# A change to a kernel

A Trainium2 kernel in raw Bass. Each change is traced through the code before it is run; then its result is given, and at the end why.

## The inputs

The reference program's inputs, by name, type and shape:

~~~text
L0_attn_x: float32 [4, 512, 512]
L0_attn_wq: float32 [2048, 512]
L0_attn_wk: float32 [512, 512]
L0_attn_wv: float32 [512, 512]
L0_attn_wo: float32 [512, 2048]
L0_attn_q_norm_w: float32 [2048]
L0_attn_k_norm_w: float32 [512]
L0_ffn_gate_w: float32 [1408, 512]
L0_ffn_up_w: float32 [1408, 512]
L0_ffn_down_w: float32 [512, 1408]
L0_ffn_gate_s: float32 [1408]
L0_ffn_up_s: float32 [1408]
L0_ffn_down_s: float32 [512]
~~~

## The kernel

This version passes the check below. Parts that the changes do not touch are left out, as marked.

~~~python
from contextlib import ExitStack
import concourse.bass as bass
import numpy as np
from concourse import mybir
F32 = mybir.dt.float32
F32R = mybir.dt.float32r
F16 = mybir.dt.float16
ACT = mybir.ActivationFunctionType
ALU = mybir.AluOpType
P = 128
B, T, D = 4, 512, 512
H, G, HD = 32, 8, 64
REP = H // G
WINDOW = 256
INTER = 1408
KC = D // P
TT = T // P
QC, KVC = H * HD // P, G * HD // P
WQKV = (H + 2 * G) * HD
NB = WINDOW // P + 1
WIN = NB * P
IC = INTER // P
RMS_EPS, LN_EPS = 1e-6, 1e-5
BIG = 1e30
VSCALE = 1024.0
NGEMM = QC + KVC + TT
NSQ = QC + KVC - 2
WBLOCKS = WQKV // T
UNITS = 2 * TT * REP
LAG = TT + 1
STEP = 6
START = 2
RING = 4
PIECE = 3
DMA = 16
RATIO = 2.0 ** (-8.0 / H)
TINY = 1e-30
CONSTANTS = 6
def projection_schedule():
    k0, q = QC, iter(range(QC))
    order = [("gemm", n) for n in range(k0 + 2)] + [("root", 0)]
    for n, count in zip(range(k0 + 2, NGEMM), (3, 3, 3, 3, 2, 2)):
        order += [("norm", next(q)) for _ in range(count)] + [("gemm", n)]
        if n == k0 + KVC + 1:
            order.append(("root", 1))
    return order + [("norm", f) for f in range(QC, QC + KVC)]
def feed_forward_pieces():
    return [(kind, c, min(PIECE, IC - c)) for c in range(0, IC, PIECE) for kind in ("gate", "up", "down")]
SCHEDULE = projection_schedule()
PIECES = feed_forward_pieces()
def attention_loops(eng, attend):
    attend(0)
    with eng.Fori(1, LAG) as n:
# ... lines 54 to 61 left out
def at_least(eng, sem, value):
    if isinstance(value, int) and value <= 0:
        return
    eng.wait_ge(sem, value)
def part_products(a_hi, a_lo, b_hi, b_lo):
    return ((a_hi, b_hi), (a_lo, b_hi), (a_hi, b_lo))
def window(i):
    first = max(0, i - NB + 1)
    return first, i - first + 1, (first - i + NB - 1) * P
def qk_stores(b, f):
    per_q, per_k = 2 * DMA, 4 * DMA
    in_batch = per_q * (f // 2) if f < QC else per_q * (QC // 2) + per_k * ((f - QC) // 2)
    return (per_q * (QC // 2) + per_k * (KVC // 2)) * b + in_batch
def sandwich_layer(nc, x, wqT, wkT, wvT, woT, q_norm, k_norm, gateT, upT, downT, gate_s, up_s, down_s, out):
    x_t = x.rearrange("b (i p) d -> b p i d", p=P)
    out_t = out.rearrange("b (i p) d -> b p i d", p=P)
    x_flat = x.rearrange("b (i p) d -> (b i) p d", p=P)
    q_scr = nc.dram_tensor("q_scr", [B * H, HD, 2, T], F32, kind="Internal").ap()
    k_scr = nc.dram_tensor("k_scr", [B * G, HD, 2, 2, T], F32, kind="Internal").ap()
    v_scr = nc.dram_tensor("v_scr", [B * G, P, TT, 2 * HD], F16, kind="Internal").ap()
    o_scr = nc.dram_tensor("o_scr", [B * TT, TT, P, 2 * REP * HD], F32, kind="Internal").ap()
    vn_scr = nc.dram_tensor("vn_scr", [P, G * HD], F32, kind="Internal").ap()
    z_scr = nc.dram_tensor("z_scr", [B * TT, P, D], F32, kind="Internal").ap()
    with ExitStack() as ctx:
        def sb(scope, name, shape, dt=F32):
            return scope.enter_context(nc.sbuf_tensor(name, shape, dt))
        def sem(name):
            return ctx.enter_context(nc.semaphore(name))
        def sems(names):
            return [sem(name) for name in names.split()]
        bank = [ctx.enter_context(nc.psum_tensor(f"bank{i}", [P, 512], F32)) for i in range(8)]
# ... lines 93 to 99 left out
        eps_rms = sb(ctx, "eps_rms", [P, 1])
        eps_tiny = sb(ctx, "eps_tiny", [P, 1])
        warm = sb(ctx, "warm", [P, 1])
        with ExitStack() as s1:
            w_hi = sb(s1, "w_hi", [P, KC, WQKV], F32R)
            w_lo = sb(s1, "w_lo", [P, KC, WQKV], F32R)
            w_stage = sb(s1, "w_stage", [P, 2, KC, T])
            xT_hi = sb(s1, "xT_hi", [P, KC, T], F32R)
            xT_lo = sb(s1, "xT_lo", [P, KC, T], F32R)
            x_in = sb(s1, "x_in", [P, TT, D])
            raw = sb(s1, "raw", [P, QC + KVC, T])
            square = sb(s1, "square", [P, 2, T])
            sum_sq = sb(s1, "sum_sq", [P, 2, T])
            inv_rms = sb(s1, "inv_rms", [P, 2, T])
            qk_hi = sb(s1, "qk_hi", [P, 2, T], F32R)
            qk_lo = sb(s1, "qk_lo", [P, 2, T], F32R)
            v_out = sb(s1, "v_out", [P, G, 2, HD], F16)
            qn_raw = sb(s1, "qn_raw", [P, QC])
            norm_w = sb(s1, "norm_w", [P, QC + KVC])
        with ExitStack() as s2:
            wo_hi = sb(s2, "wo_hi", [P, QC, D], F32R)
            wo_lo = sb(s2, "wo_lo", [P, QC, D], F32R)
            wo_stage = sb(s2, "wo_stage", [P, 2, D])
            q_st = sb(s2, "q_st", [P, 2, REP, T], F32R)
            k_st = sb(s2, "k_st", [P, 2, 2, T], F32R)
            v_st = sb(s2, "v_st", [P, 2, TT, 2 * HD], F16)
            dist = sb(s2, "dist", [P, WIN])
            slopes = sb(s2, "slopes", [P, H + 4 * REP])
            v_norm = sb(s2, "v_norm", [P, G + 2, HD])
            bias = sb(s2, "bias", [P, 2, REP, WIN])
            u_sb = sb(s2, "u_sb", [P, RING, WIN])
            low = sb(s2, "low", [P, RING])
            p_sb = sb(s2, "p_sb", [P, RING, WIN])
# ... lines 133 to 143 left out
            x_res = sb(s2, "x_res", [P, D])
            y_n = sb(s2, "y_n", [P, D])
            z_out = sb(s2, "z_out", [P, D])
        with ExitStack() as s4:
            gu_hi = sb(s4, "gu_hi", [P, KC, 2, INTER], F32R)
            gu_lo = sb(s4, "gu_lo", [P, KC, 2, INTER], F32R)
            dn_hi = sb(s4, "dn_hi", [P, IC, D], F32R)
# ... lines 151 to 164 left out
        const_ready, x_loaded, norm_loaded, norm_ready, vn_stored = sems(
            "const_ready x_loaded norm_loaded norm_ready vn_stored")
# ... lines 167 to 169 left out
        ln_stats, ln_moments, ln_var, ln_rstd, ln_done = sems("ln_stats ln_moments ln_var ln_rstd ln_done")
        xT_psum, xT_hi_ready, xT_ready, gemm_done = sems("xT_psum xT_hi_ready xT_ready gemm_done")
        raw_ready, sq_ready, acc_ready, ssq_psum, root_ready, inv_ready = sems(
            "raw_ready sq_ready acc_ready ssq_psum root_ready inv_ready")
        scaled, qk_hi_ready, qk_ready, v_hi_ready, v_ready, v_stored = sems(
            "scaled qk_hi_ready qk_ready v_hi_ready v_ready v_stored")
        qk_stored = sems("qk_stored0 qk_stored1")
        held = sem("held")
        heads_loaded, o_stored, wo_loaded = sems("heads_loaded0 heads_loaded1"), sems("o_stored0 o_stored1"), sems("wo_loaded0 wo_loaded1")
        dist_ready, bias_ready, vn_loaded = sems("dist_ready bias_ready vn_loaded")
        s_psum, u_ready, p_ready, pT_psum, pT_hi_ready, pT_ready, pv_done = sems(
            "s_psum u_ready p_ready pT_psum pT_hi_ready pT_ready pv_done")
        inv_sum_ready, o_low_ready, o_raw_ready, o_mid_ready, o_ready = sems(
            "inv_sum_ready o_low_ready o_raw_ready o_mid_ready o_ready")
        wo_hi_ready, wo_ready, tile_loaded, res1_loaded, oT_psum, oT_hi_ready, oT_ready, oT_used = sems(
            "wo_hi_ready wo_ready tile_loaded res1_loaded oT_psum oT_hi_ready oT_ready oT_used")
# ... lines 186 to 203 left out
        def hold(eng):
            eng.sem_inc(held, 1)
        @block.sync
        def _(sp):
# ... lines 208 to 217 left out
            def project(b, last=False):
                if not last:
                    sp.wait_ge(xT_psum, KC * b + KC)
                    sp.dma_start(x_in[:], x_t[bass.ds(b + 1, 1)].rearrange("a p i d -> p (a i) d")).then_inc(x_loaded, DMA)
                for kind, n in SCHEDULE:
                    if kind == "gemm" and n == QC and isinstance(b, int) and b == 0:
                        sp.wait_ge(v_norm_ready, 1)
                        sp.dma_start(vn_scr, raw[:, QC + KVC - 1]).then_inc(vn_stored, DMA)
                    if kind == "gemm" and n >= QC + KVC:
                        i = n - QC - KVC
                        sp.wait_ge(v_ready, TT * b + i + 1)
                        sp.dma_start(v_scr[bass.ds(b * G, G), :, i].rearrange("g p n -> p g n"),
                                     v_out[:].rearrange("p g t d -> p g (t d)")).then_inc(v_stored, DMA)
                    if kind == "norm":
                        sp.wait_ge(qk_ready, (QC + KVC) * b + n + 1)
                        for part, tile in enumerate((qk_hi, qk_lo)):
                            src = tile[:, n % 2].bitcast(F32)
                            if n < QC:
                                sp.dma_start(q_scr[bass.ds(b * H + 2 * n, 2), :, part].rearrange("h d n -> (h d) n"), src).then_inc(qk_stored[n % 2], DMA)
                            else:
                                for copy in range(2):
                                    sp.dma_start(k_scr[bass.ds(b * G + 2 * (n - QC), 2), :, copy, part].rearrange("h d n -> (h d) n"), src).then_inc(qk_stored[n % 2], DMA)
            project(0)
            with sp.Fori(1, B - 1) as b:
                project(b)
            project(B - 1, last=True)
            def stage1_stored(eng):
                for s in range(2):
                    eng.wait_ge(qk_stored[s], qk_stores(B, 0))
                eng.wait_ge(v_stored, DMA * B * TT)
                eng.wait_ge(vn_stored, DMA)
            stage1_stored(sp)
            def load_heads(n, s):
                at_least(sp, pv_done, UNITS * (n - 1) + UNITS // 2 * (s + 1))
                g = 2 * n + s
                sp.dma_start(k_st[:, s].bitcast(F32),
                             k_scr[bass.ds(g, 1)].rearrange("a d c t n -> (a d c) t n")).then_inc(heads_loaded[s], DMA)
                sp.dma_start(q_st[:, s].bitcast(F32),
                             q_scr[bass.ds(g * REP, REP)].rearrange("h d t n -> (d t) h n")).then_inc(heads_loaded[s], DMA)
                sp.dma_start(v_st[:, s],
                             v_scr[bass.ds(g, 1)].rearrange("a p i n -> (a p) i n")).then_inc(heads_loaded[s], DMA)
            def store_o(n, s, tiles):
                for i in tiles:
                    sp.wait_ge(o_ready, 2 * TT * n + TT * s + i + 1)
                    sp.dma_start(o_scr[bass.ds(n, 1), i, :, s * REP * HD:(s + 1) * REP * HD].rearrange("a p c -> (a p) c"),
                                 o_out[:, i % 2].rearrange("p r d -> p (r d)")).then_inc(o_stored[i % 2], DMA)
# ... lines 264 to 266 left out
            def load_residual(t):
                at_least(sp, z_ready, t)
                sp.dma_start(x_res[:], x_flat[bass.ds(t, 1)].rearrange("a p d -> (a p) d")).then_inc(res1_loaded, DMA)
            def store_z(t):
                sp.wait_ge(z_ready, t + 1)
                sp.dma_start(z_scr[bass.ds(t, 1)].rearrange("a p d -> (a p) d"), z_out[:]).then_inc(z_stored, DMA)
            def attend(n, tile=None):
                load_heads(n, 0)
                if tile is not None:
                    for k in range(2):
                        sp.wait_ge(o_stored[k], DMA * (4 * (n - 1) + 2 - k))
                    hold(sp)
                    load_o(*tile)
                store_o(n - 1, 0, [TT - 1])
                store_o(n - 1, 1, range(TT - 1))
                load_heads(n, 1)
                store_o(n - 1, 1, [TT - 1])
                store_o(n, 0, [0])
                if tile is not None:
                    t = TT * tile[0] + tile[1]
                    if not isinstance(t, int):
                        store_z(t - 1)
                    load_residual(t)
                store_o(n, 0, range(1, TT - 1))
            load_heads(0, 0)
            load_heads(0, 1)
            sp.dma_start(v_norm[:, 0:G].rearrange("p g d -> p (g d)"), vn_scr).then_inc(vn_loaded, DMA)
            sp.dma_start(v_norm[:, G:G + 2].rearrange("p g d -> p (g d)"), vn_scr[:, 0:2 * HD]).then_inc(vn_loaded, DMA)
            for i in range(TT):
                for c in range(QC // TT * i, QC // TT * (i + 1)):
                    at_least(sp, wo_ready, c - 1)
                    sp.dma_start(wo_stage[:, c % 2], woT[P * c:P * c + P, :]).then_inc(wo_loaded[c % 2], DMA)
                if i < TT - 1:
                    store_o(0, 0, [i])
            with sp.Fori(1, LAG) as n:
                attend(n)
            attend(LAG, (0, 0))
            with sp.Fori(1, TT) as i:
                attend(LAG + i, (0, i))
# ... lines 306 to 351 left out
        def _(pool):
# ... lines 353 to 358 left out
            nc.gpsimd.affine_select(out=ident[:], in_=ident[:], compare_op=ALU.not_equal, fill=1.0, base=0,
                                    pattern=[[-1, P]], channel_multiplier=1).then_inc(const_ready, 1)
            def inverse_root(count, var_ready, value, done):
                pool.wait_ge(var_ready, value)
                nc.gpsimd.tensor_tensor(out=rstd[:, 0:count], in0=var_eps[:, 0:count], in1=minus_half[:, 0:count],
                                        op=ALU.pow).then_inc(done, 1)
            with pool.Fori(0, B) as b:
                inverse_root(TT, ln_var, b + 1, ln_rstd)
            for s in range(2):
                pool.wait_ge(qk_stored[s], qk_stores(B, 0))
            pool.wait_ge(v_stored, DMA * B * TT)
            nc.gpsimd.iota(dist[:], pattern=[[-1, WIN]], base=WINDOW, channel_multiplier=1,
                           allow_small_or_imprecise_dtypes=True).then_inc(dist_ready, 1)
            for h in range(H + 4 * REP):
                nc.gpsimd.memset(slopes[:, h:h + 1], float(np.float32(RATIO ** (h % H)))).then_inc(dist_ready, 1)
            pool.wait_ge(dist_ready, 1 + H + 4 * REP)
            nc.gpsimd.affine_select(out=dist[:], in_=dist[:], compare_op=ALU.is_ge, fill=BIG, base=WINDOW,
                                    pattern=[[-1, WIN]], channel_multiplier=1).then_inc(dist_ready, 1)
            pool.wait_ge(dist_ready, 2 + H + 4 * REP)
            nc.gpsimd.affine_select(out=dist[:], in_=dist[:], compare_op=ALU.is_ge, fill=BIG, base=0,
                                    pattern=[[1, WIN]], channel_multiplier=-1).then_inc(dist_ready, 1)
            pool.wait_ge(dist_ready, 3 + H + 4 * REP)
            def make_bias(n, q, s):
                at_least(pool, u_ready, UNITS * (n - 1) + UNITS // 2 * (s + 1))
                hold(pool)
                nc.gpsimd.tensor_tensor(out=bias[:, s], in0=dist[:].unsqueeze(1).broadcast_to([P, REP, WIN]),
                                        in1=slopes[:, bass.ds(2 * REP * q + REP * s, REP)].unsqueeze(2).broadcast_to([P, REP, WIN]),
                                        op=ALU.mult).then_inc(bias_ready, 1)
            def finish_o(n, q, s, i):
                a = 2 * TT * n + TT * s + i
                pool.wait_ge(inv_sum_ready, a + 1)
                pool.wait_ge(o_raw_ready, a + 1)
                at_least(pool, o_ready, a)
                nc.gpsimd.tensor_tensor(out=o_mid[:], in0=o_raw[:, i % 2],
                                        in1=inv_sum[:, i % 2].unsqueeze(2).broadcast_to([P, REP, HD]),
                                        op=ALU.mult).then_inc(o_mid_ready, 1)
                pool.wait_ge(o_mid_ready, a + 1)
                at_least(pool, o_stored[i % 2], DMA * (TT * n + TT // 2 * s + i // 2))
                hold(pool)
                nc.gpsimd.tensor_tensor(out=o_out[:, i % 2], in0=o_mid[:],
                                        in1=v_norm[:, bass.ds(2 * q + s, 1)].broadcast_to([P, REP, HD]),
                                        op=ALU.mult).then_inc(o_ready, 1)
            def split_wo(c):
                pool.wait_ge(wo_loaded[c % 2], DMA * (c // 2 + 1))
                nc.gpsimd.tensor_copy(wo_hi[:, c], wo_stage[:, c % 2]).then_inc(wo_hi_ready, 1)
                pool.wait_ge(wo_hi_ready, c + 1)
                nc.gpsimd.tensor_tensor(out=wo_lo[:, c], in0=wo_stage[:, c % 2], in1=wo_hi[:, c].bitcast(F32),
                                        op=ALU.subtract).then_inc(wo_ready, 1)
            def add_residual(t):
                pool.wait_ge(y_normed, t + 1)
                pool.wait_ge(res1_loaded, DMA * (t + 1))
                at_least(pool, z_stored, DMA * t)
                nc.gpsimd.tensor_tensor(out=z_out[:], in0=y_n[:], in1=x_res[:], op=ALU.add).then_inc(z_ready, 1)
            def attend(n, q, tile=None):
                for i in range(TT // 2, TT):
                    finish_o(n - 1, q - 1, 1, i)
                make_bias(n, q, 1)
                for i in range(TT):
                    finish_o(n, q, 0, i)
                    if i == 0 and tile is not None and not (isinstance(tile, int) and tile == 0):
                        add_residual(tile - 1)
                make_bias(n + 1, q + 1, 0)
                for i in range(TT // 2):
                    finish_o(n, q, 1, i)
                if tile is not None:
                    inverse_root(1, y_var, tile + 1, y_rstd)
            make_bias(0, 0, 0)
            make_bias(0, 0, 1)
            pool.wait_ge(vn_loaded, 2 * DMA)
            for i in range(TT):
                for c in range(QC // TT * i, QC // TT * (i + 1)):
                    split_wo(c)
                finish_o(0, 0, 0, i)
            make_bias(1, 1, 0)
            for i in range(TT // 2):
                finish_o(0, 0, 1, i)
            with pool.Fori(1, LAG) as n:
                attend(n, n)
            attend(LAG, 1, 0)
            with pool.Fori(1, TT) as i:
                attend(LAG + i, i + 1, i)
# ... lines 440 to 462 left out
        def _(act):
            act.wait_ge(const_ready, CONSTANTS)
            nc.scalar.activation(warm[:], ones[:, 0:1], ACT.Sqrt)
            def round_xT(b):
                for kc in range(KC):
                    act.wait_ge(xT_psum, KC * b + kc + 1)
                    nc.scalar.activation(xT_hi[:, kc], bank[4 + kc % 2][:], ACT.Copy).then_inc(xT_hi_ready, 1)
            def norm_of_v():
                act.wait_ge(w_loaded[1], DMA * WBLOCKS // 2)
                for kc in range(KC):
                    nc.scalar.activation(raw[:, QC + kc], w_stage[:, 1, kc], ACT.Square).then_inc(v_squared, 1)
                act.wait_ge(v_norm_psum, 1)
                nc.scalar.activation(raw[:, QC + KVC - 1], bank[7][:], ACT.Sqrt, scale=VSCALE ** -2,
                                     bias=eps_tiny[:]).then_inc(v_norm_ready, 1)
            def project(b, last=False):
                first = isinstance(b, int) and b == 0
                for kind, n in SCHEDULE:
                    if kind == "norm":
                        act.wait_ge(scaled, (QC + KVC) * b + n + 1)
                        at_least(act, qk_stored[n % 2], qk_stores(b, n))
                        nc.scalar.activation(qk_hi[:, n % 2], raw[:, n], ACT.Copy).then_inc(qk_hi_ready, 1)
                    elif kind == "root":
                        act.wait_ge(ssq_psum, 2 * b + n + 1)
                        if first and n == 1:
                            act.wait_ge(v_scaled, 1)
                        nc.scalar.activation(inv_rms[:, n], bank[6 + n][:], ACT.Sqrt, scale=1.0 / (D if n else H * HD),
                                             bias=eps_rms[:]).then_inc(root_ready, 1)
                    elif kind == "gemm" and n < QC + KVC:
                        if first and n == QC:
                            norm_of_v()
                        if first and n == QC + KVC - 1:
                            act.wait_ge(vn_stored, DMA)
                            act.wait_ge(v_inv_ready, 1)
                        act.wait_ge(gemm_done, NGEMM * b + n + 1)
                        at_least(act, qk_ready, (QC + KVC) * (b - 1) + n + 1)
                        nc.scalar.activation(raw[:, n], bank[n % 4][:], ACT.Copy).then_inc(raw_ready, 1)
                        if n in (0, QC):
                            at_least(act, ssq_psum, 2 * (b - 1) + n // QC + 1)
                            dst = sum_sq[:, n // QC]
                        else:
                            m = n - 1 - n // QC
                            at_least(act, acc_ready, NSQ * b + m - 1)
                            dst = square[:, m % 2]
                        nc.scalar.activation(dst, bank[n % 4][:], ACT.Square).then_inc(sq_ready, 1)
                    elif kind == "gemm":
                        i = n - QC - KVC
                        act.wait_ge(gemm_done, NGEMM * b + n + 1)
                        at_least(act, v_stored, DMA * (TT * b + i))
                        nc.scalar.activation(v_out[:, :, 0], bank[n % 4][:].rearrange("p (g d) -> p g d", g=G),
                                             ACT.Copy).then_inc(v_hi_ready, 1)
                if not last:
                    round_xT(b + 1)
            round_xT(0)
            project(0)
            with act.Fori(1, B - 1) as b:
                project(b)
            project(B - 1, last=True)
            nc.scalar.activation(warm[:], ones[:, 0:1], ACT.Exp)
            def exps(n, u):
                A, i, r = UNITS * n + u, u // REP % TT, u % REP
                a, w = 2 * TT * n + u // REP, P * window(i)[1]
# ... lines 524 to 544 left out
            def attend(n, tile=None):
                for u in range(UNITS):
                    for lag, work in ((2, round_pT), (0, exps), (5, copy_low)):
                        nn, uu = (n, u - lag) if u >= lag else (n - 1, UNITS + u - lag)
                        if not (isinstance(nn, int) and nn < 0) and (work is not copy_low or uu % REP == REP - 1):
                            work(nn, uu)
                    m, at = divmod(u - START - 1, STEP)
                    if tile is not None and m in range(4) and at == 0:
                        round_oT(tile, m)
# ... lines 554 to 566 left out
            def feed_forward(m, last=False):
                for c in range(IC):
                    C = IC * m + c
# ... lines 570 to 591 left out
        def _(dve):
# ... lines 593 to 615 left out
            def split_weights(j):
                hi, lo = (w[:, :, T * j:T * j + T] for w in (w_hi, w_lo))
                dve.wait_ge(w_loaded[j % 2], DMA * (j // 2 + 1))
                if j == WBLOCKS - 1:
                    dve.wait_ge(v_norm_ready, 1)
                    nc.vector.reciprocal(inv_rms[:, 1], raw[:, QC + KVC - 1]).then_inc(v_inv_ready, 1)
                    dve.wait_ge(v_inv_ready, 1)
                    nc.vector.tensor_tensor(w_stage[:, 1], w_stage[:, 1], inv_rms[:, 1:2].broadcast_to([P, KC, T]), ALU.mult).then_inc(v_scaled, 1)
                    dve.wait_ge(v_scaled, 1)
                nc.vector.tensor_copy(hi, w_stage[:, j % 2]).then_inc(w_hi_ready, 1)
                dve.wait_ge(w_hi_ready, j + 1)
                nc.vector.tensor_tensor(lo, w_stage[:, j % 2], hi.bitcast(F32), ALU.subtract).then_inc(w_ready, 1)
            def split_raw(b, f):
                dve.wait_ge(qk_hi_ready, (QC + KVC) * b + f + 1)
                nc.vector.tensor_tensor(qk_lo[:, f % 2], raw[:, f], qk_hi[:, f % 2].bitcast(F32), ALU.subtract).then_inc(qk_ready, 1)
            def project(b, last=False):
                first = isinstance(b, int) and b == 0
                for kind, n in SCHEDULE:
                    if kind == "norm":
                        dve.wait_ge(inv_ready, 2 * b + n // QC + 1)
                        nc.vector.scalar_tensor_tensor(raw[:, n], raw[:, n], norm_w[:, n:n + 1], inv_rms[:, n // QC],
                                                       ALU.mult, ALU.mult).then_inc(scaled, 1)
                        if n not in (0, QC):
                            split_raw(b, n - 1)
                        if n in (QC - 1, QC + KVC - 1):
                            split_raw(b, n)
                    elif kind == "root":
                        dve.wait_ge(root_ready, 2 * b + n + 1)
                        nc.vector.reciprocal(inv_rms[:, n], inv_rms[:, n]).then_inc(inv_ready, 1)
                    elif n < QC + KVC:
                        if first and n % 4 == 0:
                            split_weights(n // 4)
                        if first and n == QC + 2:
                            split_weights(WBLOCKS - 1)
                        if not last and n == QC:
                            stats_x(b + 1)
                        if n not in (0, QC):
                            m = n - 1 - n // QC
                            dve.wait_ge(sq_ready, (QC + KVC) * b + n + 1)
                            at_least(dve, acc_ready, NSQ * b + m)
                            nc.vector.tensor_tensor(sum_sq[:, n // QC], sum_sq[:, n // QC], square[:, m % 2], ALU.add).then_inc(acc_ready, 1)
                        if not last and n == QC + KVC - 1:
                            norm_x(b + 1)
                    else:
                        dve.wait_ge(v_hi_ready, TT * b + n - QC - KVC + 1)
                        nc.vector.tensor_tensor(v_out[:, :, 1], bank[n % 4][:].rearrange("p (g d) -> p g d", g=G), v_out[:, :, 0],
                                                ALU.subtract).then_inc(v_ready, 1)
                if not last:
                    split_xT(b + 1)
# ... lines 665 to 671 left out
            with dve.Fori(1, B - 1) as b:
                project(b)
            project(B - 1, last=True)
            def add_bias(n, u):
                A, i = UNITS * n + u, u // REP % TT
                _, tiles, at = window(i)
                w = P * tiles
# ... lines 679 to 712 left out
            def attend(n, tile=None):
                for u in range(UNITS):
                    add_bias(n, u)
                    for lag, work in ((2, split_pT), (1, invert_sums), (6, add_low)):
                        nn, uu = (n, u - lag) if u >= lag else (n - 1, UNITS + u - lag)
                        if not (isinstance(nn, int) and nn < 0) and (work is split_pT or uu % REP == REP - 1):
                            work(nn, uu)
                    m, at = divmod(u - START - 2, STEP)
                    if tile is not None and m in range(4) and at == 0:
                        split_oT(tile, m)
                    if u == START and tile is not None and not (isinstance(tile, int) and tile == 0):
                        norm_y(tile - 1, bank[7])
                if tile is not None:
                    stats_y(tile, bank[7])
# ... lines 727 to 752 left out
            def feed_forward(m, last=False):
                first = isinstance(m, int) and m == 0
                for c in range(IC):
                    C = IC * m + c
# ... lines 757 to 790 left out
        def _(pe):
# ... lines 792 to 844 left out
            def scores(n, u):
                A, s, i, r = UNITS * n + u, 2 * u // UNITS, u // REP % TT, u % REP
                key, tiles, _ = window(i)
                w = P * tiles
                if u % (UNITS // 2) == 0:
                    pe.wait_ge(heads_loaded[s], 3 * DMA * (n + 1))
                at_least(pe, u_ready, A - 1)
                for part in range(2):
                    mm = nc.tensor.matmul(bank[u % 2][:, 0:w], q_st[:, s, r, P * i:P * i + P],
# ... lines 854 to 892 left out
            def attend(n, tile=None):
                for u in range(UNITS):
                    scores(n, u)
                    for lag, work in ((2, transpose_p), (4, weigh_values)):
                        nn, uu = (n, u - lag) if u >= lag else (n - 1, UNITS + u - lag)
                        if not (isinstance(nn, int) and nn < 0):
                            work(nn, uu)
                    if tile is not None:
                        m, at = divmod(u - START, STEP)
                        if m in range(4) and at == 0:
                            transpose_o(tile, m)
                        m, at = divmod(u - START - 4, STEP)
                        if m in range(4):
                            if m == 0 and at == 0:
                                at_least(pe, y_normed, tile)
                                if isinstance(tile, int):
                                    pe.wait_ge(wo_ready, QC)
                            project_o(tile, m, (2 * at, 2 * at + 1), bank[7])
# ... lines 911 to 934 left out
            def gate_and_up(m, c):
                C = IC * m + c
# ... lines 937 to 970 left out
def kernel(L0_attn_x, L0_attn_wq, L0_attn_wk, L0_attn_wv, L0_attn_wo, L0_attn_q_norm_w, L0_attn_k_norm_w,
# ... lines 972 to 974 left out
    def columns(a):
        return a.reshape(-1, P).T
# ... lines 977 to 984 left out
    args = {name: nc.dram_tensor(name, a.shape, mybir.dt.from_np(a.dtype), kind="ExternalInput").ap() for name, a in arrays.items()}
    out = nc.dram_tensor("out", (B, T, D), F32, kind="ExternalOutput").ap()
# ... lines 987 to 990 left out
~~~

## The check

Each version is built for the chip and then run in the instruction-level simulator with its race detector on. The run must end, and the outputs must be finite and agree with the reference within bounds. A version can fail by a data race, a semaphore race, a deadlock, NaN or inf, wrong values, a read of memory that it has not written, or a refusal by the build. The simulator fills memory that was never written with NaN and refuses most reads of bytes that still belong to an earlier tile.

## Change 1, to the kernel above

~~~diff
--- before.py
+++ after.py
@@ -25,6 +25,8 @@
 VSCALE = 1024.0
 NGEMM = QC + KVC + TT
 NSQ = QC + KVC - 2
+QK_RING = 4
+LATE = 14
 WBLOCKS = WQKV // T
 UNITS = 2 * TT * REP
 LAG = TT + 1
@@ -37,13 +39,17 @@
 TINY = 1e-30
 CONSTANTS = 6
 def projection_schedule():
-    k0, q = QC, iter(range(QC))
-    order = [("gemm", n) for n in range(k0 + 2)] + [("root", 0)]
-    for n, count in zip(range(k0 + 2, NGEMM), (3, 3, 3, 3, 2, 2)):
-        order += [("norm", next(q)) for _ in range(count)] + [("gemm", n)]
-        if n == k0 + KVC + 1:
+    order, norms, late = [], iter(range(LATE)), iter(range(LATE, QC + KVC))
+    for n in range(NGEMM):
+        order.append(("gemm", n))
+        order += [("late norm", f) for f, _ in zip(late, range(2))]
+        if n == QC + 1:
+            order.append(("root", 0))
+        if n > QC:
+            order += [("norm", f) for f, _ in zip(norms, range(2))]
+        if n == QC + KVC + 1:
             order.append(("root", 1))
-    return order + [("norm", f) for f in range(QC, QC + KVC)]
+    return order
 def feed_forward_pieces():
     return [(kind, c, min(PIECE, IC - c)) for c in range(0, IC, PIECE) for kind in ("gate", "up", "down")]
 SCHEDULE = projection_schedule()
@@ -69,15 +75,13 @@
     first = max(0, i - NB + 1)
     return first, i - first + 1, (first - i + NB - 1) * P
 def qk_stores(b, f):
-    per_q, per_k = 2 * DMA, 4 * DMA
-    in_batch = per_q * (f // 2) if f < QC else per_q * (QC // 2) + per_k * ((f - QC) // 2)
-    return (per_q * (QC // 2) + per_k * (KVC // 2)) * b + in_batch
+    return DMA * ((QC + KVC) // QK_RING * b + f // QK_RING)
 def sandwich_layer(nc, x, wqT, wkT, wvT, woT, q_norm, k_norm, gateT, upT, downT, gate_s, up_s, down_s, out):
     x_t = x.rearrange("b (i p) d -> b p i d", p=P)
     out_t = out.rearrange("b (i p) d -> b p i d", p=P)
     x_flat = x.rearrange("b (i p) d -> (b i) p d", p=P)
     q_scr = nc.dram_tensor("q_scr", [B * H, HD, 2, T], F32, kind="Internal").ap()
-    k_scr = nc.dram_tensor("k_scr", [B * G, HD, 2, 2, T], F32, kind="Internal").ap()
+    k_scr = nc.dram_tensor("k_scr", [B * G, HD, 2, T], F32, kind="Internal").ap()
     v_scr = nc.dram_tensor("v_scr", [B * G, P, TT, 2 * HD], F16, kind="Internal").ap()
     o_scr = nc.dram_tensor("o_scr", [B * TT, TT, P, 2 * REP * HD], F32, kind="Internal").ap()
     vn_scr = nc.dram_tensor("vn_scr", [P, G * HD], F32, kind="Internal").ap()
@@ -100,10 +104,13 @@
         eps_rms = sb(ctx, "eps_rms", [P, 1])
         eps_tiny = sb(ctx, "eps_tiny", [P, 1])
         warm = sb(ctx, "warm", [P, 1])
+        dist = sb(ctx, "dist", [P, WIN])
+        slopes = sb(ctx, "slopes", [P, H + 4 * REP])
+        early = ctx.enter_context(ExitStack())
+        bias = sb(early, "bias", [P, 2, REP, WIN])
         with ExitStack() as s1:
             w_hi = sb(s1, "w_hi", [P, KC, WQKV], F32R)
             w_lo = sb(s1, "w_lo", [P, KC, WQKV], F32R)
-            w_stage = sb(s1, "w_stage", [P, 2, KC, T])
             xT_hi = sb(s1, "xT_hi", [P, KC, T], F32R)
             xT_lo = sb(s1, "xT_lo", [P, KC, T], F32R)
             x_in = sb(s1, "x_in", [P, TT, D])
@@ -111,22 +118,20 @@
             square = sb(s1, "square", [P, 2, T])
             sum_sq = sb(s1, "sum_sq", [P, 2, T])
             inv_rms = sb(s1, "inv_rms", [P, 2, T])
-            qk_hi = sb(s1, "qk_hi", [P, 2, T], F32R)
-            qk_lo = sb(s1, "qk_lo", [P, 2, T], F32R)
-            v_out = sb(s1, "v_out", [P, G, 2, HD], F16)
+            v_out = sb(s1, "v_out", [P, 2, G, 2, HD], F16)
             qn_raw = sb(s1, "qn_raw", [P, QC])
             norm_w = sb(s1, "norm_w", [P, QC + KVC])
+            with ExitStack() as before_norms:
+                w_stage = sb(before_norms, "w_stage", [P, 2, KC, T])
+            qk = sb(s1, "qk", [P, QK_RING, 2, T], F32R)
         with ExitStack() as s2:
             wo_hi = sb(s2, "wo_hi", [P, QC, D], F32R)
             wo_lo = sb(s2, "wo_lo", [P, QC, D], F32R)
-            wo_stage = sb(s2, "wo_stage", [P, 2, D])
+            wo_stage = sb(s2, "wo_stage", [P, TT, D])
             q_st = sb(s2, "q_st", [P, 2, REP, T], F32R)
             k_st = sb(s2, "k_st", [P, 2, 2, T], F32R)
             v_st = sb(s2, "v_st", [P, 2, TT, 2 * HD], F16)
-            dist = sb(s2, "dist", [P, WIN])
-            slopes = sb(s2, "slopes", [P, H + 4 * REP])
             v_norm = sb(s2, "v_norm", [P, G + 2, HD])
-            bias = sb(s2, "bias", [P, 2, REP, WIN])
             u_sb = sb(s2, "u_sb", [P, RING, WIN])
             low = sb(s2, "low", [P, RING])
             p_sb = sb(s2, "p_sb", [P, RING, WIN])
@@ -144,6 +149,7 @@
             x_res = sb(s2, "x_res", [P, D])
             y_n = sb(s2, "y_n", [P, D])
             z_out = sb(s2, "z_out", [P, D])
+        early.close()
         with ExitStack() as s4:
             gu_hi = sb(s4, "gu_hi", [P, KC, 2, INTER], F32R)
             gu_lo = sb(s4, "gu_lo", [P, KC, 2, INTER], F32R)
@@ -171,11 +177,10 @@
         xT_psum, xT_hi_ready, xT_ready, gemm_done = sems("xT_psum xT_hi_ready xT_ready gemm_done")
         raw_ready, sq_ready, acc_ready, ssq_psum, root_ready, inv_ready = sems(
             "raw_ready sq_ready acc_ready ssq_psum root_ready inv_ready")
-        scaled, qk_hi_ready, qk_ready, v_hi_ready, v_ready, v_stored = sems(
-            "scaled qk_hi_ready qk_ready v_hi_ready v_ready v_stored")
-        qk_stored = sems("qk_stored0 qk_stored1")
+        scaled, qk_hi_ready, qk_ready, v_hi_ready, v_ready = sems("scaled qk_hi_ready qk_ready v_hi_ready v_ready")
+        qk_stored, v_stored = sems("qk_stored0 qk_stored1 qk_stored2 qk_stored3"), sems("v_stored0 v_stored1")
         held = sem("held")
-        heads_loaded, o_stored, wo_loaded = sems("heads_loaded0 heads_loaded1"), sems("o_stored0 o_stored1"), sems("wo_loaded0 wo_loaded1")
+        heads_loaded, o_stored, wo_loaded = sems("heads_loaded0 heads_loaded1"), sems("o_stored0 o_stored1"), sem("wo_loaded")
         dist_ready, bias_ready, vn_loaded = sems("dist_ready bias_ready vn_loaded")
         s_psum, u_ready, p_ready, pT_psum, pT_hi_ready, pT_ready, pv_done = sems(
             "s_psum u_ready p_ready pT_psum pT_hi_ready pT_ready pv_done")
@@ -220,38 +225,41 @@
                     sp.wait_ge(xT_psum, KC * b + KC)
                     sp.dma_start(x_in[:], x_t[bass.ds(b + 1, 1)].rearrange("a p i d -> p (a i) d")).then_inc(x_loaded, DMA)
                 for kind, n in SCHEDULE:
-                    if kind == "gemm" and n == QC and isinstance(b, int) and b == 0:
+                    if kind == "gemm" and n == QC + 1 and isinstance(b, int) and b == 0:
                         sp.wait_ge(v_norm_ready, 1)
                         sp.dma_start(vn_scr, raw[:, QC + KVC - 1]).then_inc(vn_stored, DMA)
                     if kind == "gemm" and n >= QC + KVC:
                         i = n - QC - KVC
                         sp.wait_ge(v_ready, TT * b + i + 1)
                         sp.dma_start(v_scr[bass.ds(b * G, G), :, i].rearrange("g p n -> p g n"),
-                                     v_out[:].rearrange("p g t d -> p g (t d)")).then_inc(v_stored, DMA)
+                                     v_out[:, i % 2].rearrange("p g t d -> p g (t d)")).then_inc(v_stored[i % 2], DMA)
+                    if kind == "root" and n == 0 and last:
+                        stage1_stored(b)
+                        sp.wait_ge(vn_stored, DMA)
                     if kind == "norm":
-                        sp.wait_ge(qk_ready, (QC + KVC) * b + n + 1)
-                        for part, tile in enumerate((qk_hi, qk_lo)):
-                            src = tile[:, n % 2].bitcast(F32)
-                            if n < QC:
-                                sp.dma_start(q_scr[bass.ds(b * H + 2 * n, 2), :, part].rearrange("h d n -> (h d) n"), src).then_inc(qk_stored[n % 2], DMA)
-                            else:
-                                for copy in range(2):
-                                    sp.dma_start(k_scr[bass.ds(b * G + 2 * (n - QC), 2), :, copy, part].rearrange("h d n -> (h d) n"), src).then_inc(qk_stored[n % 2], DMA)
+                        store_qk(b, n)
+                    if kind == "late norm" and not (isinstance(b, int) and b == 0):
+                        store_qk(b - 1, n)
+            def store_qk(b, f):
+                sp.wait_ge(qk_ready, (QC + KVC) * b + f + 1)
+                scr, head = (q_scr, b * H + 2 * f) if f < QC else (k_scr, b * G + 2 * (f - QC))
+                sp.dma_start(scr[bass.ds(head, 2)].rearrange("h d t n -> (h d) t n"),
+                             qk[:, f % QK_RING].bitcast(F32)).then_inc(qk_stored[f % QK_RING], DMA)
+            def stage1_stored(batches):
+                for s in range(QK_RING):
+                    sp.wait_ge(qk_stored[s], qk_stores(batches, 0))
+                for s in range(2):
+                    sp.wait_ge(v_stored[s], DMA * batches * TT // 2)
             project(0)
             with sp.Fori(1, B - 1) as b:
                 project(b)
             project(B - 1, last=True)
-            def stage1_stored(eng):
-                for s in range(2):
-                    eng.wait_ge(qk_stored[s], qk_stores(B, 0))
-                eng.wait_ge(v_stored, DMA * B * TT)
-                eng.wait_ge(vn_stored, DMA)
-            stage1_stored(sp)
             def load_heads(n, s):
                 at_least(sp, pv_done, UNITS * (n - 1) + UNITS // 2 * (s + 1))
                 g = 2 * n + s
-                sp.dma_start(k_st[:, s].bitcast(F32),
-                             k_scr[bass.ds(g, 1)].rearrange("a d c t n -> (a d c) t n")).then_inc(heads_loaded[s], DMA)
+                for copy in range(2):
+                    sp.dma_start(k_st[copy:P:2, s].bitcast(F32),
+                                 k_scr[bass.ds(g, 1)].rearrange("a d t n -> (a d) t n")).then_inc(heads_loaded[s], DMA)
                 sp.dma_start(q_st[:, s].bitcast(F32),
                              q_scr[bass.ds(g * REP, REP)].rearrange("h d t n -> (d t) h n")).then_inc(heads_loaded[s], DMA)
                 sp.dma_start(v_st[:, s],
@@ -270,8 +278,14 @@
             def store_z(t):
                 sp.wait_ge(z_ready, t + 1)
                 sp.dma_start(z_scr[bass.ds(t, 1)].rearrange("a p d -> (a p) d"), z_out[:]).then_inc(z_stored, DMA)
-            def attend(n, tile=None):
+            def load_wo(group):
+                at_least(sp, wo_ready, TT * group)
+                sp.dma_start(wo_stage[:], woT.rearrange("(g c p) d -> g p c d", g=QC // TT, p=P)[bass.ds(group, 1)]
+                             .rearrange("a p c d -> p (a c) d")).then_inc(wo_loaded, DMA)
+            def attend(n, tile=None, wo=False):
                 load_heads(n, 0)
+                if wo:
+                    load_wo(n)
                 if tile is not None:
                     for k in range(2):
                         sp.wait_ge(o_stored[k], DMA * (4 * (n - 1) + 2 - k))
@@ -288,18 +302,19 @@
                         store_z(t - 1)
                     load_residual(t)
                 store_o(n, 0, range(1, TT - 1))
+            sp.wait_ge(gemm_done, NGEMM * B)
             load_heads(0, 0)
             load_heads(0, 1)
             sp.dma_start(v_norm[:, 0:G].rearrange("p g d -> p (g d)"), vn_scr).then_inc(vn_loaded, DMA)
             sp.dma_start(v_norm[:, G:G + 2].rearrange("p g d -> p (g d)"), vn_scr[:, 0:2 * HD]).then_inc(vn_loaded, DMA)
-            for i in range(TT):
-                for c in range(QC // TT * i, QC // TT * (i + 1)):
-                    at_least(sp, wo_ready, c - 1)
-                    sp.dma_start(wo_stage[:, c % 2], woT[P * c:P * c + P, :]).then_inc(wo_loaded[c % 2], DMA)
-                if i < TT - 1:
-                    store_o(0, 0, [i])
-            with sp.Fori(1, LAG) as n:
-                attend(n)
+            for f in range(LATE, QC + KVC):
+                store_qk(B - 1, f)
+            load_wo(0)
+            stage1_stored(B)
+            store_o(0, 0, range(TT - 1))
+            with sp.Fori(1, LAG - 1) as n:
+                attend(n, wo=True)
+            attend(LAG - 1)
             attend(LAG, (0, 0))
             with sp.Fori(1, TT) as i:
                 attend(LAG + i, (0, i))
@@ -362,11 +377,7 @@
                 pool.wait_ge(var_ready, value)
                 nc.gpsimd.tensor_tensor(out=rstd[:, 0:count], in0=var_eps[:, 0:count], in1=minus_half[:, 0:count],
                                         op=ALU.pow).then_inc(done, 1)
-            with pool.Fori(0, B) as b:
-                inverse_root(TT, ln_var, b + 1, ln_rstd)
-            for s in range(2):
-                pool.wait_ge(qk_stored[s], qk_stores(B, 0))
-            pool.wait_ge(v_stored, DMA * B * TT)
+            inverse_root(TT, ln_var, 1, ln_rstd)
             nc.gpsimd.iota(dist[:], pattern=[[-1, WIN]], base=WINDOW, channel_multiplier=1,
                            allow_small_or_imprecise_dtypes=True).then_inc(dist_ready, 1)
             for h in range(H + 4 * REP):
@@ -378,6 +389,8 @@
             nc.gpsimd.affine_select(out=dist[:], in_=dist[:], compare_op=ALU.is_ge, fill=BIG, base=0,
                                     pattern=[[1, WIN]], channel_multiplier=-1).then_inc(dist_ready, 1)
             pool.wait_ge(dist_ready, 3 + H + 4 * REP)
+            with pool.Fori(1, B) as b:
+                inverse_root(TT, ln_var, b + 1, ln_rstd)
             def make_bias(n, q, s):
                 at_least(pool, u_ready, UNITS * (n - 1) + UNITS // 2 * (s + 1))
                 hold(pool)
@@ -398,23 +411,28 @@
                 nc.gpsimd.tensor_tensor(out=o_out[:, i % 2], in0=o_mid[:],
                                         in1=v_norm[:, bass.ds(2 * q + s, 1)].broadcast_to([P, REP, HD]),
                                         op=ALU.mult).then_inc(o_ready, 1)
-            def split_wo(c):
-                pool.wait_ge(wo_loaded[c % 2], DMA * (c // 2 + 1))
-                nc.gpsimd.tensor_copy(wo_hi[:, c], wo_stage[:, c % 2]).then_inc(wo_hi_ready, 1)
-                pool.wait_ge(wo_hi_ready, c + 1)
-                nc.gpsimd.tensor_tensor(out=wo_lo[:, c], in0=wo_stage[:, c % 2], in1=wo_hi[:, c].bitcast(F32),
+            def split_wo(group, i):
+                chunk = bass.ds(TT * group + i, 1)
+                pool.wait_ge(wo_loaded, DMA * (group + 1))
+                hold(pool)
+                nc.gpsimd.tensor_copy(wo_hi[:, chunk], wo_stage[:, i:i + 1]).then_inc(wo_hi_ready, 1)
+                pool.wait_ge(wo_hi_ready, TT * group + i + 1)
+                hold(pool)
+                nc.gpsimd.tensor_tensor(out=wo_lo[:, chunk], in0=wo_stage[:, i:i + 1], in1=wo_hi[:, chunk].bitcast(F32),
                                         op=ALU.subtract).then_inc(wo_ready, 1)
             def add_residual(t):
                 pool.wait_ge(y_normed, t + 1)
                 pool.wait_ge(res1_loaded, DMA * (t + 1))
                 at_least(pool, z_stored, DMA * t)
                 nc.gpsimd.tensor_tensor(out=z_out[:], in0=y_n[:], in1=x_res[:], op=ALU.add).then_inc(z_ready, 1)
-            def attend(n, q, tile=None):
+            def attend(n, q, tile=None, wo=False):
                 for i in range(TT // 2, TT):
                     finish_o(n - 1, q - 1, 1, i)
                 make_bias(n, q, 1)
                 for i in range(TT):
                     finish_o(n, q, 0, i)
+                    if wo:
+                        split_wo(n - 1, i)
                     if i == 0 and tile is not None and not (isinstance(tile, int) and tile == 0):
                         add_residual(tile - 1)
                 make_bias(n + 1, q + 1, 0)
@@ -426,14 +444,12 @@
             make_bias(0, 0, 1)
             pool.wait_ge(vn_loaded, 2 * DMA)
             for i in range(TT):
-                for c in range(QC // TT * i, QC // TT * (i + 1)):
-                    split_wo(c)
                 finish_o(0, 0, 0, i)
             make_bias(1, 1, 0)
             for i in range(TT // 2):
                 finish_o(0, 0, 1, i)
             with pool.Fori(1, LAG) as n:
-                attend(n, n)
+                attend(n, n, wo=True)
             attend(LAG, 1, 0)
             with pool.Fori(1, TT) as i:
                 attend(LAG + i, i + 1, i)
@@ -467,20 +483,26 @@
                 for kc in range(KC):
                     act.wait_ge(xT_psum, KC * b + kc + 1)
                     nc.scalar.activation(xT_hi[:, kc], bank[4 + kc % 2][:], ACT.Copy).then_inc(xT_hi_ready, 1)
-            def norm_of_v():
+            def square_v():
                 act.wait_ge(w_loaded[1], DMA * WBLOCKS // 2)
                 for kc in range(KC):
                     nc.scalar.activation(raw[:, QC + kc], w_stage[:, 1, kc], ACT.Square).then_inc(v_squared, 1)
+            def norm_of_v():
                 act.wait_ge(v_norm_psum, 1)
                 nc.scalar.activation(raw[:, QC + KVC - 1], bank[7][:], ACT.Sqrt, scale=VSCALE ** -2,
                                      bias=eps_tiny[:]).then_inc(v_norm_ready, 1)
+            def norm(b, f):
+                act.wait_ge(scaled, (QC + KVC) * b + f + 1)
+                at_least(act, qk_stored[f % QK_RING], qk_stores(b, f))
+                nc.scalar.activation(qk[:, f % QK_RING, 0], raw[:, f], ACT.Copy).then_inc(qk_hi_ready, 1)
             def project(b, last=False):
                 first = isinstance(b, int) and b == 0
                 for kind, n in SCHEDULE:
                     if kind == "norm":
-                        act.wait_ge(scaled, (QC + KVC) * b + n + 1)
-                        at_least(act, qk_stored[n % 2], qk_stores(b, n))
-                        nc.scalar.activation(qk_hi[:, n % 2], raw[:, n], ACT.Copy).then_inc(qk_hi_ready, 1)
+                        norm(b, n)
+                    elif kind == "late norm":
+                        if not first:
+                            norm(b - 1, n)
                     elif kind == "root":
                         act.wait_ge(ssq_psum, 2 * b + n + 1)
                         if first and n == 1:
@@ -488,6 +510,8 @@
                         nc.scalar.activation(inv_rms[:, n], bank[6 + n][:], ACT.Sqrt, scale=1.0 / (D if n else H * HD),
                                              bias=eps_rms[:]).then_inc(root_ready, 1)
                     elif kind == "gemm" and n < QC + KVC:
+                        if first and n == QC - 1:
+                            square_v()
                         if first and n == QC:
                             norm_of_v()
                         if first and n == QC + KVC - 1:
@@ -507,8 +531,8 @@
                     elif kind == "gemm":
                         i = n - QC - KVC
                         act.wait_ge(gemm_done, NGEMM * b + n + 1)
-                        at_least(act, v_stored, DMA * (TT * b + i))
-                        nc.scalar.activation(v_out[:, :, 0], bank[n % 4][:].rearrange("p (g d) -> p g d", g=G),
+                        at_least(act, v_stored[i % 2], DMA * (TT // 2 * b + i // 2))
+                        nc.scalar.activation(v_out[:, i % 2, :, 0], bank[n % 4][:].rearrange("p (g d) -> p g d", g=G),
                                              ACT.Copy).then_inc(v_hi_ready, 1)
                 if not last:
                     round_xT(b + 1)
@@ -517,6 +541,8 @@
             with act.Fori(1, B - 1) as b:
                 project(b)
             project(B - 1, last=True)
+            for f in range(LATE, QC + KVC):
+                norm(B - 1, f)
             nc.scalar.activation(warm[:], ones[:, 0:1], ACT.Exp)
             def exps(n, u):
                 A, i, r = UNITS * n + u, u // REP % TT, u % REP
@@ -627,26 +653,31 @@
                 nc.vector.tensor_tensor(lo, w_stage[:, j % 2], hi.bitcast(F32), ALU.subtract).then_inc(w_ready, 1)
             def split_raw(b, f):
                 dve.wait_ge(qk_hi_ready, (QC + KVC) * b + f + 1)
-                nc.vector.tensor_tensor(qk_lo[:, f % 2], raw[:, f], qk_hi[:, f % 2].bitcast(F32), ALU.subtract).then_inc(qk_ready, 1)
+                nc.vector.tensor_tensor(qk[:, f % QK_RING, 1], raw[:, f], qk[:, f % QK_RING, 0].bitcast(F32), ALU.subtract).then_inc(qk_ready, 1)
+            def norm(b, f):
+                dve.wait_ge(inv_ready, 2 * b + f // QC + 1)
+                nc.vector.scalar_tensor_tensor(raw[:, f], raw[:, f], norm_w[:, f:f + 1], inv_rms[:, f // QC],
+                                               ALU.mult, ALU.mult).then_inc(scaled, 1)
+                if f:
+                    split_raw(b, f - 1)
+                if f == QC + KVC - 1:
+                    split_raw(b, f)
             def project(b, last=False):
                 first = isinstance(b, int) and b == 0
                 for kind, n in SCHEDULE:
                     if kind == "norm":
-                        dve.wait_ge(inv_ready, 2 * b + n // QC + 1)
-                        nc.vector.scalar_tensor_tensor(raw[:, n], raw[:, n], norm_w[:, n:n + 1], inv_rms[:, n // QC],
-                                                       ALU.mult, ALU.mult).then_inc(scaled, 1)
-                        if n not in (0, QC):
-                            split_raw(b, n - 1)
-                        if n in (QC - 1, QC + KVC - 1):
-                            split_raw(b, n)
+                        norm(b, n)
+                    elif kind == "late norm":
+                        if not first:
+                            norm(b - 1, n)
                     elif kind == "root":
                         dve.wait_ge(root_ready, 2 * b + n + 1)
                         nc.vector.reciprocal(inv_rms[:, n], inv_rms[:, n]).then_inc(inv_ready, 1)
                     elif n < QC + KVC:
-                        if first and n % 4 == 0:
-                            split_weights(n // 4)
-                        if first and n == QC + 2:
-                            split_weights(WBLOCKS - 1)
+                        if first and n == 0:
+                            split_weights(0)
+                        if first and n % 4 == 1:
+                            split_weights(n // 4 + 1)
                         if not last and n == QC:
                             stats_x(b + 1)
                         if n not in (0, QC):
@@ -658,7 +689,7 @@
                             norm_x(b + 1)
                     else:
                         dve.wait_ge(v_hi_ready, TT * b + n - QC - KVC + 1)
-                        nc.vector.tensor_tensor(v_out[:, :, 1], bank[n % 4][:].rearrange("p (g d) -> p g d", g=G), v_out[:, :, 0],
+                        nc.vector.tensor_tensor(v_out[:, (n - QC) % 2, :, 1], bank[n % 4][:].rearrange("p (g d) -> p g d", g=G), v_out[:, (n - QC) % 2, :, 0],
                                                 ALU.subtract).then_inc(v_ready, 1)
                 if not last:
                     split_xT(b + 1)
@@ -672,6 +703,8 @@
             with dve.Fori(1, B - 1) as b:
                 project(b)
             project(B - 1, last=True)
+            for f in range(LATE, QC + KVC):
+                norm(B - 1, f)
             def add_bias(n, u):
                 A, i = UNITS * n + u, u // REP % TT
                 _, tiles, at = window(i)
@@ -847,7 +880,7 @@
                 key, tiles, _ = window(i)
                 w = P * tiles
                 if u % (UNITS // 2) == 0:
-                    pe.wait_ge(heads_loaded[s], 3 * DMA * (n + 1))
+                    pe.wait_ge(heads_loaded[s], 4 * DMA * (n + 1))
                 at_least(pe, u_ready, A - 1)
                 for part in range(2):
                     mm = nc.tensor.matmul(bank[u % 2][:, 0:w], q_st[:, s, r, P * i:P * i + P],
~~~

### Trace

1. Hunks in order.
- Constants: `QK_RING = 4`, `LATE = 14`.
- `projection_schedule` is rewritten with a "late norm" kind.
- `qk_stores` now counts a 4-slot ring; `k_scr` loses its copy axis.
- `dist`, `slopes` and `bias` move ahead of s1, and `w_stage` shares bytes with the new `qk`. `v_out` gets two slots, `wo_stage` four, and `early.close()` comes before s4.
- Semaphores: four `qk_stored`, two `v_stored`, one `wo_loaded`.
- SP: `store_qk`, `stage1_stored(batches)`, K loaded by two DMAs, a grouped `load_wo`, a new prologue.
- Pool: `dist` is built early, the store waits are removed, and `split_wo` moves into `attend`.
- ACT: `square_v` is split off, `norm` added. DVE: `norm`, a new weight-split schedule, a `v_out` slot. PE: `heads_loaded` at 4*DMA.

2. Schedule. NGEMM = 24. Late norms 14..19 follow gemms 0, 1, 2. Norms 0..13 follow gemms 17..23, two each, which makes 14. Root 0 follows gemm 17 and root 1 follows gemm 21, as before. PE's own loop over the gemms is left out, so it is not judged.

3. Norm ring. There are 20 chunks per batch, five per slot, so `qk_stores(b, f)` = 16*(5b + f//4). For b=1, f=13, slot 1, the wait is 16*8: five stores in batch 0 plus f=1, 5, 9. That count is right. `split_raw(b, 13)` now runs inside `norm(b, 14)`, in the next batch. Can SP, blocked on `qk_ready` 20b+14, stall that? DVE reaches late norm 14 after gemm 0 of batch b+1, whose x was loaded at the top of SP's `project(b)`. No cycle. After the last batch the loop `for f in range(LATE, QC + KVC): norm(B - 1, f)` on ACT and DVE supplies it.

4. `w_stage` against `qk`. The first `qk` write is ACT's `norm(0, 0)`, behind `scaled` 1. DVE reaches that after gemm 17, where `n % 4 == 1` gives `split_weights(5)`, the last reader of `w_stage`. ACT's own read, `square_v`, is at n=15. It needs the third load of slot 1; DVE has already run split 3 at n=9. Closed by the `scaled` wait.

5. Space in s1, per partition: w_hi and w_lo 98304, xT pair 16384, x_in 8192, raw 40960, square, sum_sq and inv_rms 12288, v_out 4096, small 144, w_stage/qk 16384. The sum is 196752. With bias 12288, dist 1536 and slopes 192 it is 210768. The Trainium skill puts usable SBUF at about 208 KiB. That leaves about 2,000 for the constants, of which seven lines are left out. Two 128-column fp32 constants would be 1024. The total cannot be formed, so nothing is concluded.

6. V and K data. `v_out` slot `(n - QC) % 2` equals i % 2, since KVC is 4. ACT waits `v_stored[i % 2]` at 16*(2b + i//2), two stores per slot per batch. K: `k_st[copy:P:2, s]` puts d at partition 2d+copy, matching the old `(a d c)` order. Four DMAs per slot match `4 * DMA * (n + 1)`.

7. Early head loads. In s2, counting from the shared base, wo_stage sits at 64–72 KiB, q_st at 72–88, k_st at 88–96, v_st at 96–98. They lie over w_lo and xT_hi, whose last readers are the gemms; `sp.wait_ge(gemm_done, NGEMM * B)` covers them. Do PE's scores overwrite banks 0 and 1 while V of gemms 20 and 21 is being read? SP waited `v_ready` 16 for its last V store before `load_heads(0, 0)`, and PE waits `heads_loaded`. Ordered. The loads read batch 0 of the scratch, and `stage1_stored(b)` with b=3 ran at root 0.

8. Pool's removed waits were two on `qk_stored` and one on `v_stored`. They protected `dist`, `slopes` and `bias`, which no longer lie over s1. Whether another s2 tensor reaches `qk` at about 176 KiB depends on lines left out.

9. Output projection weights. SP: `load_wo(0)` has no wait; then `store_o(0, 0, range(TT - 1))` stores i=0, 1, 2. Then `with sp.Fori(1, LAG - 1) as n: attend(n, wo=True)`. Its first lines are `load_heads(n, 0)`, `if wo: load_wo(n)`, and `load_wo` starts with `at_least(sp, wo_ready, TT * group)`. For n=1 the value is a register, so SP waits for `wo_ready` ≥ 4. The following lines, `store_o(n - 1, 0, [TT - 1])` and `store_o(n - 1, 1, range(TT - 1))`, come only after it.

10. Who raises `wo_ready`? Only `split_wo`, called in Pool's `attend` under `if wo:` as `split_wo(n - 1, i)`. The prologue's calls are removed. So the first increment needs Pool inside `attend(1)`, past `finish_o(0, 0, 1, 2)`, `finish_o(0, 0, 1, 3)` and `make_bias`. Can Pool get there?

11. Pool's prologue by hand, with wait `o_stored[i % 2]` ≥ 16*(4n + 2s + i//2):
- (s=0, i=0): 0; (0,1): 0.
- (0,2): `o_stored[0]` ≥ 16, store i=0 done.
- (0,3): `o_stored[1]` ≥ 16, store i=1 done.
- (1,0): `o_stored[0]` ≥ 32, stores i=0 and 2 done.
- (1,1): `o_stored[1]` ≥ 32, which needs the stores (0,0,1) and (0,0,3).

Store (0,0,3) is `store_o(n - 1, 0, [TT - 1])` of SP's `attend(1)`, behind `load_wo(1)`. `o_stored[1]` stands at 16.

12. Is there another route? `o_stored` is raised only in `store_o`, on SP, and SP runs in order. In the old version the SP prologue interleaved wo loads with stores and Pool split wo in its own prologue, so no such wait stood ahead of store (0,0,3). Is SP able to reach `load_wo(1)`? `load_heads(1, 0)` needs `pv_done` ≥ 16, the first half of pair 0, which its stores do not obstruct before that. Even if SP stopped there it would not pass. The cycle is closed: SP waits for `wo_ready` 4, Pool at `finish_o(0, 0, 1, 1)` waits for `o_stored[1]` 32, and each comes after the other's wait.

13. Remaining places. The group indices agree (SP groups 0..3, Pool n-1 for n=1..4). The `wo_stage` rearrange gives [P, 4, 512]. The s4 base shift touches lines left out.

14. Weighing. Stage 1 traces clean in the printed lines; space and s2 extent stay open. The cycle at SP `load_wo(1)` against Pool's sixth `finish_o` is certain on every schedule, since it is fixed by two program orders and exact counts. The forecast is a hang early in attention.

Verdict before the run: it deadlocks (chance of passing: 3 in 100).

### Result

The version deadlocked.

~~~text
DeadlockException: Deadlock detected!
simulate(): machine quiescent with 10 timeline(s) still parked — deadlock:
  Core 0: DVE waits for ACT, ACT waits for DVE.
  The program has branches, so an instruction said to be still to come may never run.
  Core 0: DVE is stuck at I-5355 (TensorTensor, kernel.py:656): qk_hi_ready (Sem130) is 2 and must be >= 3. ACT I-2355 (Activation, kernel.py:497) would add 1, but ACT is stuck at it; 41 more instructions would add to it.
  Core 0: ACT is stuck at I-2355 (Activation, kernel.py:497): scaled (Sem129) is 3 and must be >= 4. DVE I-5357 (TensorScalarPtr, kernel.py:659) would add 1, but comes 1 instruction after I-5355, where DVE is stuck; 40 more instructions would add to it.
  Core 0: PE is stuck at I-8829 (EventSemaphore, just before kernel.py:839): acc_ready (Sem125) is 17 and must be >= 18. DVE I-5362 (TensorTensor, kernel.py:687) would add 1, but comes 4 instructions after I-5355, where DVE is stuck; 36 more instructions would add to it.
  Core 0: PL is stuck at I-1249 (TensorTensor, kernel.py:378): ln_var (Sem116) is 2 and must be >= 3. DVE I-5593 (TensorScalarPtr, kernel.py:629) would add 1, but comes 108 instructions after I-535
~~~

## Trying a fix

DVE waits at split_raw for qk_hi_ready 3 and holds 2; ACT waits in norm for scaled 4 and holds 3. Scaled 3 with qk_hi_ready 2 means that chunks 0, 1 and 3 came, not 2. `zip(norms, range(2))` draws from `norms` before finding `range(2)` empty, so each call discards a chunk: 0, 1, then 3, 4. Step 2 miscounted this. DVE's norm 3 waits for chunk 2's high part, which ACT never makes. `zip(late, range(2))` slips alike. The PL line is cut. Putting `range(2)` first discards nothing. Steps 9 to 12 found a second, hidden cycle: `load_wo(n)` waits for `wo_ready` 4n, raised only after `finish_o` (n, 0, 3), which needs later SP stores. It must follow those stores.

~~~diff
--- before.py
+++ after.py
@@ -43,9 +43,9 @@
     for n in range(NGEMM):
         order.append(("gemm", n))
-        order += [("late norm", f) for f, _ in zip(late, range(2))]
+        order += [("late norm", f) for _, f in zip(range(2), late)]
         if n == QC + 1:
             order.append(("root", 0))
         if n > QC:
-            order += [("norm", f) for f, _ in zip(norms, range(2))]
+            order += [("norm", f) for _, f in zip(range(2), norms)]
         if n == QC + KVC + 1:
             order.append(("root", 1))
@@ -285,6 +285,4 @@
             def attend(n, tile=None, wo=False):
                 load_heads(n, 0)
-                if wo:
-                    load_wo(n)
                 if tile is not None:
                     for k in range(2):
@@ -303,4 +301,6 @@
                     load_residual(t)
                 store_o(n, 0, range(1, TT - 1))
+                if wo:
+                    load_wo(n)
             sp.wait_ge(gemm_done, NGEMM * B)
             load_heads(0, 0)
~~~

Norms 0..13 and late norms 14..19 now each occur once. At the end of SP's attend(n), stores through (n, 0, 2) are issued, so Pool can finish (n, 0, 3), split group n-1 and release `load_wo(n)`; attend(n+1) consumes it. Groups 0..3 still give `wo_ready` 16. The remaining risk is a hidden race: Pool's dropped store waits and the s4 base shift touch left-out tensors and lines. Chance of passing: 72 in 100.

The patched version passed the check.

The run confirms the two edits together on this check; no run tested the `load_wo` move alone, and the patched version was not run on a chip. The patch cures the fault. It gives up issuing `load_wo(n)` at the head of SP's `attend`, so its wait now stands after the stores of `attend(n)`, right before `load_heads(n + 1, 0)`. "each call discards a chunk" is false: the call at gemm 21 yields 12 and 13 and discards nothing.

## Why change 1 failed

Python's `zip` asks its arguments in order and drops what it drew once a later one is empty; before the change, `next(q)` ran exactly `count` times. The second hang rests on the code alone: an in-order engine must issue the stores that a count needs before it waits for that count; the old prologues interleaved them. The Trainium skill says that engines run in parallel and synchronise only through semaphores, so these same waits would hang a chip (not run).

The trace in hindsight. Right outcome by a wrong cause: the hang is in batch 0's projection.

In step 2 this is false: "Norms 0..13 follow gemms 17..23, two each, which makes 14". Ten are scheduled, after gemms 17 to 21. "Late norms 14..19 follow gemms 0, 1, 2" is false too: 14, 15 follow gemm 0 and 17, 18 follow gemm 1.

Step 3's "No cycle" and step 14's "Stage 1 traces clean" and "a hang early in attention" fall with it. So do step 3's "five per slot" and "That count is right": with the chunks lost, slot 1 would get f=1, 9, 13, 17 in batch 0 and f=1, 9 in batch 1 before chunk 13, six stores where the wait counts eight.

Steps 9 to 12, the `load_wo(1)` cycle, agree with the printed code as a second hang, which the failing run did not reach. The patched version does not have it, since `load_wo(n)` follows the stores there. Step 12's "no such wait stood ahead of store (0,0,3)" holds only of a wait that needs that store: the old SP prologue did wait for `wo_ready`, up to 14, ahead of it, but Pool raised that count before `finish_o(0, 0, 0, 3)`.

Space in step 5 was no build obstacle here.

To carry over. When a schedule is built by zipping a shared iterator with a `range`, list the items it really yields, since the iterator placed first loses one each time the range ends while it still has items; then compare them with waits that count by item number.
